# A change to a kernel

A Trainium2 kernel in Tile for eight cores. Each change is traced through the code before it is run; then its result is given, and at the end why.

## The reference

~~~python
import numpy as np
import jax
import jax.numpy as jnp
def _softmax(x, axis=-1):
    return jax.nn.softmax(x, axis=axis)
def _gelu(x):
    return jax.nn.gelu(x, approximate=True)
def _silu(x):
    return jax.nn.silu(x)
def _sigmoid(x):
    return jax.nn.sigmoid(x)
def _layernorm(x, axis=-1, eps=1e-05):
    m = jnp.mean(x, axis=axis, keepdims=True)
    v = jnp.var(x, axis=axis, keepdims=True)
    return (x - m) / jnp.sqrt(v + eps)
def _scatter_add(tgt, idx, src, axis=0):
    return tgt.at[idx].add(src)
def _segment_sum(src, seg, n):
    return jax.ops.segment_sum(src, seg, n)
kernel_name = 'mk_xattn_ffn_d1_seqx_r4_86066b'
def setup_float32(seed: int=0):
    np.random.seed(seed)
    _w = jnp.asarray
    def _rec_inputs():
        import jax
        import jax.numpy as jnp
        _rk = jax.random.key(0)
        x = 7.22e-05 + 1 * jax.random.normal(jax.random.fold_in(_rk, 1), (4, 512, 512), jnp.float32)
        _lenS = 512 - jax.random.randint(jax.random.fold_in(_rk, 7), (4,), 0, max(1, 512 // 4) + 1, jnp.int32)
        _lenS2 = 512 - jax.random.randint(jax.random.fold_in(_rk, 8), (4,), 0, max(1, 512 // 4) + 1, jnp.int32)
        _ctx_1024P = jax.random.normal(jax.random.fold_in(_rk, 11), (4, 16, 256), jnp.float32)
        _ctx_1024c = jax.random.dirichlet(jax.random.fold_in(_rk, 511), 0.3 * jnp.ones((16,), jnp.float32), (4, 512))
        _ctx_1024t = jnp.einsum('bsk,bkd->bsd', _ctx_1024c, _ctx_1024P)
        _ctx_1024t = _ctx_1024t * jax.lax.rsqrt(jnp.mean(jnp.square(_ctx_1024t)) + 1e-12) * 0.953939
        ctx_1024 = 2.81802e-05 + 1.00001 * (_ctx_1024t + 0.3 * jax.random.normal(jax.random.fold_in(_rk, 611), (4, 512, 256), jnp.float32))
        return (x, ctx_1024)
    x, ctx_1024 = _rec_inputs()
    def _L0_xattn_setup():
        import jax, jax.numpy as jnp
        import numpy as np
        key = jax.random.key(0)
        ks = jax.random.split(key, 6)
        B, L, N, C, D = (8, 128, 512, 256, 128)
        return {'teacher_logits': jax.random.normal(ks[0], (B, L, N), dtype=jnp.float32), 'teacher_features': jax.random.normal(ks[1], (B, N, C), dtype=jnp.float32), 'Wq': jax.random.normal(ks[2], (D, C), dtype=jnp.float32) * (1.0 / np.sqrt(C)), 'bq': jnp.zeros((D,), dtype=jnp.float32), 'Wk': jax.random.normal(ks[3], (D, C), dtype=jnp.float32) * (1.0 / np.sqrt(C)), 'bk': jnp.zeros((D,), dtype=jnp.float32)}
    _L0_xattn_all = _L0_xattn_setup()
    _L0_xattn_in = {k: v for k, v in _L0_xattn_all.items() if k in ('Wq', 'bq', 'Wk', 'bk')}
    del _L0_xattn_all
    def _L0_ffn_setup():
        import jax, jax.numpy as jnp
        import numpy as np
        EPS = 1e-08
        def _bit_quant(w):
            scale = jnp.maximum(jnp.mean(jnp.abs(w)), EPS)
            w_ternary = jnp.clip(jnp.round(w / scale), -1.0, 1.0)
            return w + jax.lax.stop_gradient(w_ternary - w)
        key = jax.random.key(0)
        k = jax.random.split(key, 5)
        emb, dff = (512, 2048)
        B, S = (4, 512)
        x = jax.random.normal(k[0], (B, S, emb), dtype=jnp.float32)
        w1 = jax.random.normal(k[1], (dff, emb), dtype=jnp.float32) * 0.02
        b1 = jax.random.normal(k[2], (dff,), dtype=jnp.float32) * 0.02
        w2 = jax.random.normal(k[3], (emb, dff), dtype=jnp.float32) * 0.02
        b2 = jax.random.normal(k[4], (emb,), dtype=jnp.float32) * 0.02
        return {'x': x, 'w1': w1, 'b1': b1, 'w2': w2, 'b2': b2}
    _L0_ffn_all = _L0_ffn_setup()
    _L0_ffn_in = {k: v for k, v in _L0_ffn_all.items() if k in ('w1', 'b1', 'w2', 'b2')}
    del _L0_ffn_all
    return {'x': x, 'ctx_1024': ctx_1024, 'L0_xattn_Wq': _L0_xattn_in['Wq'], 'L0_xattn_bq': _L0_xattn_in['bq'], 'L0_xattn_Wk': _L0_xattn_in['Wk'], 'L0_xattn_bk': _L0_xattn_in['bk'], 'L0_ffn_w1': _L0_ffn_in['w1'], 'L0_ffn_b1': _L0_ffn_in['b1'], 'L0_ffn_w2': _L0_ffn_in['w2'], 'L0_ffn_b2': _L0_ffn_in['b2']}
def reference_float32(x, ctx_1024, L0_xattn_Wq, L0_xattn_bq, L0_xattn_Wk, L0_xattn_bk, L0_ffn_w1, L0_ffn_b1, L0_ffn_w2, L0_ffn_b2):
    import jax
    import jax.numpy as jnp
    def _L0_xattn_ref(teacher_logits, teacher_features, Wq, bq, Wk, bk):
        import jax, jax.numpy as jnp
        import numpy as np
        query = jnp.einsum('bnc,dc->bnd', teacher_features, Wq) + bq
        key = jnp.einsum('bnc,dc->bnd', teacher_features, Wk) + bk
        energy = jnp.einsum('bnd,bmd->bnm', query, key)
        attention = jax.nn.softmax(energy, axis=-1)
        x_m = jnp.einsum('bln,bmn->blm', teacher_logits, attention)
        return x_m
    def _L0_ffn_ref(x, w1, b1, w2, b2):
        import jax, jax.numpy as jnp
        import numpy as np
        EPS = 1e-08
        def _bit_quant(w):
            scale = jnp.maximum(jnp.mean(jnp.abs(w)), EPS)
            w_ternary = jnp.clip(jnp.round(w / scale), -1.0, 1.0)
            return w + jax.lax.stop_gradient(w_ternary - w)
        w1q = _bit_quant(w1)
        w2q = _bit_quant(w2)
        h = jnp.einsum('bsd,fd->bsf', x, w1q) + b1
        h = jax.nn.gelu(h, approximate=False)
        return jnp.einsum('bsf,df->bsd', h, w2q) + b2
    x = x + _L0_xattn_ref(_layernorm(x, axis=-1), ctx_1024, L0_xattn_Wq, L0_xattn_bq, L0_xattn_Wk, L0_xattn_bk)
    x = x + _L0_ffn_ref(_layernorm(x, axis=-1), L0_ffn_w1, L0_ffn_b1, L0_ffn_w2, L0_ffn_b2)
    return x
_drawn_inputs = setup_float32
def setup_float32(seed=0):
    import zlib
    import numpy as np
    out = dict(_drawn_inputs(seed))
    spreads = {'L0_xattn_bq': (0.0, 0.1), 'L0_xattn_bk': (0.0, 2.0)}
    factors = {'L0_ffn_b1': 57.884, 'L0_ffn_b2': 64.0}
    for name, (base, spread) in spreads.items():
        noise = np.random.default_rng([zlib.crc32(name.encode()), seed]).standard_normal(out[name].shape)
        drawn = base * np.exp(spread * noise) if base else spread * noise
        out[name] = jnp.asarray(drawn.astype(out[name].dtype))
    for name, factor in factors.items():
        out[name] = (out[name] * factor).astype(out[name].dtype)
    return out
def setup_inputs():
    return {k: jnp.asarray(v).astype(jnp.bfloat16) for k, v in setup_float32(0).items()}
def reference(**inputs):
    out = reference_float32(**{k: v.astype(jnp.float32) for k, v in inputs.items()})
    return jax.tree.map(lambda v: v.astype(jnp.bfloat16), out)
~~~

## The kernel

This version passes the check below.

~~~python
from concourse import bass, mybir
from concourse.libnrt import PhysicalAddress, get_dma_mask_from_physical, logical_to_physical_core_id
from concourse.masks import make_identity
ALL = ("core_a", "core_b", "hbm")
BF = mybir.dt.bfloat16
F32 = mybir.dt.float32
ALU = mybir.AluOpType
ACTF = mybir.ActivationFunctionType
AX = mybir.AxisListType
ENG = mybir.EngineType
EPS = 1e-5
def input_shard_spec():
    return {
        "x": (("core_a", "core_b"), "hbm", None),
        "ctx_1024": (("core_a", "core_b"), None, None),
        "L0_ffn_w1": (ALL, None),
        "L0_ffn_w2": (None, ALL),
    }
def peer_phys(arm, rank):
    return logical_to_physical_core_id(arm.logical - arm.logical % 8 + rank, arm.node_id_4, trn_type="TRN2")
def route(arm, rank):
    phys = peer_phys(arm, rank)
    pa = PhysicalAddress.from_phys(phys, node_id=arm.node_id_4)
    return dict(pid=pa.pnc, routing_id=pa.rid, dma_engine_mask=get_dma_mask_from_physical(int(arm) % 128, phys))
def kernel(tc, ins, outs):
    nc = tc.nc
    G = [list(range(8))]
    x, ctx = ins["x"], ins["ctx_1024"]
    wq, wk = ins["L0_xattn_Wq"], ins["L0_xattn_Wk"]
    bq = ins["L0_xattn_bq"]
    w1, w2, b1, b2 = ins["L0_ffn_w1"], ins["L0_ffn_w2"], ins["L0_ffn_b1"], ins["L0_ffn_b2"]
    out = outs[0].rearrange("b s d -> (b s) d").rearrange("(r t p) d -> t p r d", t=2, p=128)
    V, A, P, T = nc.vector, nc.scalar, nc.gpsimd, nc.tensor
    CH = [(0, 0, 256), (0, 256, 512), (1, 0, 256), (1, 256, 512)]
    with tc.sbuf_pool(name="sb", bufs=1) as sb, tc.psum_pool(name="psw", bufs=1) as psw, tc.psum_pool(
        name="psz", bufs=2
    ) as psz, tc.psum_pool(name="ps", bufs=4) as psp, tc.manual_schedule():
        def bank(dt=F32):
            return psp.tile([128, 512 if dt == F32 else 1024], dt, name="bank", tag="bank")
        def zbank():
            return psz.tile([128, 512], F32, name="zbank", tag="zbank")
        def S(shape, dt, name):
            return sb.tile(shape, dt, name=name)
        c_sb, wqk = S([128, 4, 256], BF, "c_sb"), S([128, 2, 256], BF, "wqk")
        w1_sb, w2_sb, x_sb = S([128, 2, 512], BF, "w1_sb"), S([128, 4, 256], BF, "w2_sb"), S([128, 2, 512], BF, "x_sb")
        brow, bqs, b2_sb = S([16, 128], BF, "brow"), S([128, 1], BF, "bqs"), S([128, 512], BF, "b2_sb")
        zw = S([128, 128], BF, "zw")
        ident, nident = S([128, 128], BF, "ident"), S([128, 128], BF, "nident")
        scl = S([128, 128], F32, "scl")
        half = S([128, 2], F32, "half")
        tiny = S([128, 2], F32, "tiny")
        asum = [S([128, 1], F32, f"asum{w}") for w in range(2)]
        asall = [S([128, 8, 1], F32, f"asall{w}") for w in range(2)]
        W1 = [S([128, 8, 512], BF, f"W1_{j}") for j in range(2)]
        W2 = [S([128, 8, 512], BF, f"W2_{j}") for j in range(2)]
        aT = [S([128, 2, 4, 128], BF, f"aT{m}") for m in range(2)]
        ys = [S([128, 8, b - a], BF, f"ys{i}") for i, (t, a, b) in enumerate(CH)]
        A.dma_start(out=wqk[:, 0, :], in_=wq[:, :])
        A.dma_start(out=wqk[:, 1, :], in_=wk[:, :])
        cv = ctx[0].rearrange("(t p) c -> p t c", p=128)
        nc.sync.dma_start(out=c_sb[:, 0:2, :], in_=cv[:, 0:2, :])
        nc.sync.dma_start(out=c_sb[:, 2:4, :], in_=cv[:, 2:4, :])
        nc.sync.dma_start(out=x_sb[:], in_=x[0].rearrange("(t p) d -> p t d", p=128))
        nc.sync.dma_start(out=w1_sb[:], in_=w1.rearrange("(j p) d -> p j d", p=128))
        nc.sync.dma_start(out=w2_sb[:], in_=w2.rearrange("(o p) f -> p o f", p=128))
        nc.sync.dma_start(out=brow[:], in_=b1.rearrange("(t p) -> t p", p=128))
        nc.sync.dma_start(out=b2_sb[:], in_=b2.rearrange("(o p) -> o p", o=1).broadcast_to([128, 512]))
        V.memset(zw[:], 0.0)
        V.memset(tiny[:], 0.0)
        make_identity(nc, ident[:])
        P.dma_start(out=bqs[:], in_=bq.rearrange("(p o) -> p o", o=1))
        nel = 2048 * 512
        V.memset(scl[:], 0.5 / nel)
        V.memset(half[:], -0.5)
        V.tensor_scalar(out=nident[:], in0=ident[:], scalar1=-1.0, scalar2=None, op0=ALU.mult)
        A.activation(out=tiny[:, 1:2], in_=tiny[:, 0:1], func=ACTF.Exp)
        misc = psw.tile([128, 512], F32, name="misc")
        warm = psw.tile([128, 512], F32, name="warm")[:, 0:128]
        wkp, b1p = misc[:, 128:130], misc[:, 144:160]
        thp = [misc[:, 160:168], misc[:, 168:176]]
        def heat(n):
            for _ in range(n):
                T.matmul(warm, lhsT=zw[:], rhs=zw[:], start=True, stop=True)
        def tr(dst, src):
            T.transpose(out=dst, in_=src, identity=ident[:])
        with tc.collective(
            replica_groups=G,
            shared_outs=[t[:] for t in (*asall, *W1, *W2, *aT, *ys)],
            sems=9 + len(CH),
        ) as cc:
            s = cc.sems
            pat = "R p f -> S p R f"
            heat(19)
            ct = S([128, 2, 512], BF, "ct")
            ctp = bank(BF)
            ctv = ctp[:].rearrange("p (c n) -> p c n", c=2)
            def ctrans(h):
                for c in range(2):
                    for t in (2 * h, 2 * h + 1):
                        tr(ctv[:, c, t * 128 : (t + 1) * 128], c_sb[:, t, c * 128 : (c + 1) * 128])
                V.tensor_copy(out=ct[:, :, h * 256 : h * 256 + 256], in_=ctv[:, :, h * 256 : h * 256 + 256])
            ctrans(0)
            heat(1)
            mp, up = bank(), bank()
            msb = S([128, 2, 256], BF, "msb")
            for c in range(2):
                T.matmul(
                    mp[:, c * 256 : c * 256 + 256], lhsT=wqk[:, 0, c * 128 : (c + 1) * 128], rhs=wqk[:, 1, :],
                    start=True, stop=True,
                )
            A.copy(out=msb[:].rearrange("p c e -> p (c e)"), in_=mp[:])
            ctrans(1)
            heat(1)
            for c in range(2):
                T.matmul(
                    wkp[:, c : c + 1], lhsT=wqk[:, 1, c * 128 : (c + 1) * 128], rhs=bqs[:], start=True, stop=True
                )
            wkb = S([128, 2], F32, "wkb")
            V.tensor_copy(out=wkb[:], in_=wkp)
            heat(5)
            st = S([128, 2, 2, 6], F32, "st")
            mvx = S([128, 2, 2], F32, "mvx")
            V.bn_stats(out=st[:, 0, 0, :], in_=x_sb[:, 0, 0:256])
            V.bn_stats(out=st[:, 0, 1, :], in_=x_sb[:, 0, 256:512])
            for arm in tc.SwitchCoreId([ENG.PE]):
                h = arm.logical % 2
                for e_ in range(2):
                    for c in range(2):
                        T.matmul(
                            up[:, e_ * 256 : e_ * 256 + 256], lhsT=msb[:, c, e_ * 128 : (e_ + 1) * 128],
                            rhs=ct[:, c, h * 256 : h * 256 + 256], start=(c == 0), stop=(c == 1),
                        )
            junk = S([128, 1024], BF, "junk")
            def abs_sum(w, src):
                A.activation(out=junk[:], in_=src, func=ACTF.Abs, accum_out=asum[w][:])
            def exchange_sums(w):
                cc.remote_dma_broadcast_einops(asall[w][:], asum[w][:], remote_sem=s[w], repeat=pat)
                cc.wait_inc(s[w], 16, acquire=[asall[w][:]])
            uT = S([128, 2, 2, 128], BF, "uT")
            upv = up[:].rearrange("p (e m q) -> p m e q", e=2, m=2)
            V.bn_stats(out=st[:, 1, 0, :], in_=x_sb[:, 1, 0:256])
            for m in range(2):
                V.tensor_tensor(
                    out=uT[:, m], in0=upv[:, m],
                    in1=wkb[:].rearrange("p (e o) -> p e o", o=1).broadcast_to([128, 2, 128]), op=ALU.add,
                )
            V.bn_stats(out=st[:, 1, 1, :], in_=x_sb[:, 1, 256:512])
            abs_sum(0, w1_sb[:].rearrange("p j d -> p (j d)"))
            exchange_sums(0)
            xtp = bank(BF)
            xT = S([128, 4, 256], BF, "xT")
            for n in range(4):
                for t in range(2):
                    tr(xtp[:, n * 256 + t * 128 : n * 256 + (t + 1) * 128], x_sb[:, t, n * 128 : (n + 1) * 128])
            A.copy(out=xT[:].rearrange("p n l -> p (n l)"), in_=xtp[:])
            e = [zbank(), zbank()]
            for m in range(2):
                for c in range(2):
                    T.matmul(e[m][:], lhsT=uT[:, m, c, :], rhs=ct[:, c, :], start=(c == 0), stop=(c == 1))
            nmax, ssum, rsum = S([128, 2], F32, "nmax"), S([128, 2], F32, "ssum"), S([128, 2], F32, "rsum")
            pe_ = [S([128, 512], BF, f"pe{m}") for m in range(2)]
            pn = [S([128, 512], BF, f"pn{m}") for m in range(2)]
            pT = [S([128, 4, 128], BF, f"pT{m}") for m in range(2)]
            for m in range(2):
                V.tensor_reduce(out=nmax[:, m : m + 1], in_=e[m][:], axis=AX.X, op=ALU.max, negate=True)
                A.activation(
                    out=pe_[m][:], in_=e[m][:], func=ACTF.Exp, bias=nmax[:, m : m + 1], scale=1.0,
                    accum_out=ssum[:, m : m + 1],
                )
            abs_sum(1, w2_sb[:].rearrange("p o f -> p (o f)"))
            T.matmul(b1p, lhsT=brow[:], rhs=ident[0:16, 0:16], start=True, stop=True)
            b1T = S([128, 16], F32, "b1T")
            for t in range(2):
                V.bn_aggr(out=mvx[:, t, :], in_=st[:, t])
            vx, rx, sx = S([128, 2], F32, "vx"), S([128, 2], F32, "rx"), S([128, 2], F32, "sx")
            ex, nb = S([128, 2], F32, "ex"), S([128, 2], F32, "nb")
            V.tensor_scalar(out=vx[:], in0=mvx[:, :, 1], scalar1=EPS, scalar2=None, op0=ALU.add)
            P.tensor_tensor(out=rx[:], in0=vx[:], in1=half[:], op=ALU.pow)
            heat(14)
            th = [S([128, 1], F32, f"th{w}") for w in range(2)]
            def thresholds(w):
                T.matmul(thp[w], lhsT=scl[:], rhs=asall[w][:].rearrange("p r c -> p (r c)"), start=True, stop=True)
                tr_ = S([128, 1], F32, f"tr{w}")
                V.tensor_reduce(out=tr_[:], in_=thp[w], axis=AX.X, op=ALU.add)
                V.tensor_scalar(out=th[w][:], in0=tr_[:], scalar1=0.5e-8, scalar2=None, op0=ALU.max)
            def norm(m):
                V.reciprocal(out=rsum[:, m : m + 1], in_=ssum[:, m : m + 1])
                V.tensor_scalar(out=pn[m][:], in0=pe_[m][:], scalar1=rsum[:, m : m + 1], scalar2=None, op0=ALU.mult)
            ptp = bank(BF)
            def ptrans(m):
                for n in range(4):
                    tr(ptp[:, (m * 4 + n) * 128 : (m * 4 + n + 1) * 128], pn[m][:, n * 128 : (n + 1) * 128])
                V.tensor_copy(
                    out=pT[m][:].rearrange("p n m -> p (n m)"), in_=ptp[:, m * 512 : m * 512 + 512]
                )
            gl = [[S([128, 1024], BF, f"gl{w}{i}") for i in range(2)] for w in range(2)]
            q = [[S([128, 512], BF, f"q{w}_{j}") for j in range(2)] for w in range(2)]
            raw = [w1_sb[:].rearrange("p j d -> p (j d)"), w2_sb[:].rearrange("p o f -> p (o f)")]
            def qgt(w):
                V.tensor_scalar(out=gl[w][0][:], in0=raw[w], scalar1=th[w][:], scalar2=None, op0=ALU.is_gt)
            def qlt(w):
                V.tensor_scalar(
                    out=gl[w][1][:], in0=raw[w], scalar1=-1.0, scalar2=th[w][:], op0=ALU.mult, op1=ALU.is_gt
                )
            def qtrans(w, j):
                qp = bank()
                for k in range(4):
                    c0 = (j * 4 + k) * 128 if w == 0 else (k * 2 + j) * 128
                    for i, idn in enumerate((ident, nident)):
                        T.matmul(
                            qp[:, k * 128 : (k + 1) * 128], lhsT=gl[w][i][:, c0 : c0 + 128], rhs=idn[:],
                            start=(i == 0), stop=(i == 1),
                        )
                return qp
            def wsend(dst, src, sem):
                cc.remote_dma_broadcast_einops(dst[:], src[:], remote_sem=sem, repeat=pat)
                cc.wait_inc(sem, 16, acquire=[dst[:]])
            norm(0)
            thresholds(0)
            norm(1)
            ptrans(0)
            heat(4)
            ptrans(1)
            V.tensor_tensor(out=sx[:], in0=vx[:], in1=rx[:], op=ALU.mult)
            xs = [S([128, 512], BF, f"xs{t}") for t in range(2)]
            A.mul(out=xs[0][:], in_=x_sb[:, 0, :], mul=sx[:, 0:1])
            V.tensor_scalar(out=xs[1][:], in0=x_sb[:, 1, :], scalar1=sx[:, 1:2], scalar2=None, op0=ALU.mult)
            for arm in tc.SwitchCoreId([ENG.Pool]):
                me = arm.logical % 8
                for m in range(2):
                    dst = aT[m][:, me % 2]
                    cc.remote_dma(dst, pT[m][:], remote_sem=s[6 + m], local_sem=s[8], **route(arm, me ^ 1))
                    cc.remote_dma(dst, pT[m][:], remote_sem=s[6 + m], local_sem=s[8], **route(arm, me))
            for m in range(2):
                cc.wait_inc(s[6 + m], 32, acquire=[aT[m][:]])
            exchange_sums(1)
            qgt(0)
            qlt(0)
            heat(12)
            for j in range(2):
                qp = qtrans(0, j)
                A.copy(out=q[0][j][:], in_=qp[:])
                wsend(W1[j], q[0][j], s[2 + j])
            A.activation(out=tiny[:, 1:2], in_=tiny[:, 0:1], func=ACTF.Gelu)
            V.tensor_scalar(out=ex[:], in0=vx[:], scalar1=EPS, scalar2=None, op0=ALU.mult)
            V.tensor_tensor(out=nb[:], in0=mvx[:, :, 0], in1=rx[:], op=ALU.mult)
            V.tensor_copy(out=b1T[:], in_=b1p)
            heat(4)
            z = [zbank(), zbank()]
            stz = S([128, 2, 2, 6], F32, "stz")
            mvz, rz, nmz = S([128, 2, 2], F32, "mvz"), S([128, 2], F32, "rz"), S([128, 2], F32, "nmz")
            zc = [S([128, 512], BF, f"zc{t}") for t in range(2)]
            dz = [S([128, 128], BF, f"dz{t}") for t in range(2)]
            xnT = [S([128, 4, 128], BF, f"xnT{t}") for t in range(2)]
            def zview(t, m):
                return z[t][:].rearrange("p (h g c) -> p h g c", h=2, g=2)[:, :, m, :]
            def zmm(t, m):
                for n in range(4):
                    T.matmul(
                        zview(t, m), lhsT=xT[:, n, t * 128 : (t + 1) * 128], rhs=aT[m][:, :, n, :],
                        start=False, stop=(n == 3 and m == 1), skip_group_check=True,
                    )
            for t in range(2):
                T.matmul(z[t][:], lhsT=ident[:], rhs=xs[t][:], start=True, stop=False, skip_group_check=True)
            for t in range(2):
                zmm(t, 0)
            heat(3)
            for t in range(2):
                zmm(t, 1)
            def ln_head(t):
                if t == 0:
                    V.bn_stats(out=stz[:, t, 0, :], in_=z[t][:])
                V.bn_aggr(out=mvz[:, t, :], in_=stz[:, t, 0, :])
                V.tensor_tensor(out=rz[:, t : t + 1], in0=mvz[:, t, 1:2], in1=ex[:, t : t + 1], op=ALU.add)
                P.tensor_tensor(out=rz[:, t : t + 1], in0=rz[:, t : t + 1], in1=half[:, 0:1], op=ALU.pow)
                V.tensor_scalar(out=nmz[:, t : t + 1], in0=mvz[:, t, 0:1], scalar1=-1.0, scalar2=None, op0=ALU.mult)
                A.activation(out=zc[t][:], in_=z[t][:], func=ACTF.Identity, bias=nmz[:, t : t + 1], scale=1.0)
            def ln_tail(t):
                V.tensor_scalar(out=dz[t][:], in0=ident[:], scalar1=rz[:, t : t + 1], scalar2=None, op0=ALU.mult)
                heat(24 if t == 0 else 0)
                tp = bank()
                for k in range(4):
                    T.matmul(
                        tp[:, k * 128 : (k + 1) * 128], lhsT=zc[t][:, k * 128 : (k + 1) * 128], rhs=dz[t][:],
                        start=True, stop=True,
                    )
                o = xnT[t][:].rearrange("p k l -> p (k l)")
                if t == 0:
                    V.tensor_copy(out=o[:, 0:256], in_=tp[:, 0:256])
                    A.copy(out=o[:, 256:512], in_=tp[:, 256:512])
                else:
                    V.tensor_copy(out=o, in_=tp[:])
            ln_head(0)
            V.bn_stats(out=stz[:, 1, 0, :], in_=z[1][:])
            ln_tail(0)
            ln_head(1)
            thresholds(1)
            qgt(1)
            hT = S([128, 2, 16, 128], BF, "hT")
            def mm1(t, j, halves=(0, 1)):
                for g in halves:
                    hp = bank()
                    for i in range(4):
                        r = g * 4 + i
                        for k in range(4):
                            T.matmul(
                                hp[:, i * 128 : (i + 1) * 128], lhsT=W1[j][:, r, k * 128 : (k + 1) * 128],
                                rhs=xnT[t][:, k, :], start=(k == 0), stop=(k == 3),
                            )
                    for i in range(4):
                        r = g * 4 + i
                        A.activation(
                            out=hT[:, t, j * 8 + r, :], in_=hp[:, i * 128 : (i + 1) * 128], func=ACTF.Gelu,
                            bias=b1T[:, r * 2 + j : r * 2 + j + 1], scale=1.0,
                        )
            def mm2(c, j):
                t, a, b = CH[c]
                for r in range(8):
                    T.matmul(
                        y[c][:, 0 : b - a], lhsT=hT[:, t, j * 8 + r, :], rhs=W2[j][:, r, a:b],
                        start=(j == 0 and r == 0), stop=(j == 1 and r == 7),
                    )
            def addy(c):
                t, a, b = CH[c]
                V.tensor_add(out=ys[c][:, 0], in0=y[c][:, 0 : b - a], in1=x1b[:, t, a:b])
            def emit(cs):
                for arm in tc.SwitchCoreId([ENG.Pool, ENG.SP]):
                    me = arm.logical % 8
                    for c in cs:
                        t, a, b = CH[c]
                        if me:
                            cc.remote_dma(ys[c][:, me], ys[c][:, 0], remote_sem=s[9 + c], **route(arm, 0))
                        else:
                            n = sum(
                                get_dma_mask_from_physical(peer_phys(arm, r), int(arm) % 128).bit_count()
                                for r in range(1, 8)
                            )
                            cc.wait_inc(s[9 + c], n, acquire=[ys[c][:, 1:8]])
                            nc.sync.dma_start(out=out[t][:, :, a:b], in_=ys[c][:])
            def qsend(j):
                qp = qtrans(1, j)
                V.tensor_copy(out=q[1][j][:], in_=qp[:])
                wsend(W2[j], q[1][j], s[4 + j])
            mm1(0, 0, (0,))
            ln_tail(1)
            qlt(1)
            mm1(0, 0, (1,))
            qsend(0)
            mm1(1, 0, (0,))
            qsend(1)
            cc.wait_inc(s[8], 64, acquire_for_writing=[pT[0][:], pT[1][:]], block_collective=True)
            x1b = S([128, 2, 512], F32, "x1b")
            b2m = S([128, 2, 512], F32, "b2m")
            for t in range(2):
                V.tensor_scalar(
                    out=b2m[:, t, :], in0=b2_sb[:], scalar1=nb[:, t : t + 1], scalar2=None, op0=ALU.subtract
                )
                V.scalar_tensor_tensor(
                    out=x1b[:, t, :], in0=z[t][:], scalar=rx[:, t : t + 1], in1=b2m[:, t, :], op0=ALU.mult, op1=ALU.add
                )
            mm1(1, 0, (1,))
            mm1(0, 1)
            y = [zbank(), zbank()]
            mm2(0, 0)
            mm2(1, 0)
            mm1(1, 1, (0,))
            mm2(0, 1)
            addy(0)
            mm1(1, 1, (1,))
            mm2(1, 1)
            addy(1)
            emit((0, 1))
            y += [bank(), bank()]
            mm2(2, 0)
            mm2(2, 1)
            addy(2)
            mm2(3, 0)
            mm2(3, 1)
            addy(3)
            emit((2, 3))
~~~

## The check

Each version is built for the chip and then run in the instruction-level simulator with its race detector on. The run must end, and the outputs must be finite and agree with the reference within bounds. A version can fail by a data race, a semaphore race, a deadlock, NaN or inf, wrong values, a read of memory that it has not written, or a refusal by the build. The simulator fills memory that was never written with NaN and refuses most reads of bytes that still belong to an earlier tile. Tile gives a tile its slot at its first write; tiles of one tag take their slots in the order in which the code first writes them, while other ready work may be reordered; a deadlock over slots is found when the kernel is built.

## Change 1, to the kernel above

~~~diff
--- before.py
+++ after.py
@@ -32,13 +32,9 @@
     out = outs[0].rearrange("b s d -> (b s) d").rearrange("(r t p) d -> t p r d", t=2, p=128)
     V, A, P, T = nc.vector, nc.scalar, nc.gpsimd, nc.tensor
     CH = [(0, 0, 256), (0, 256, 512), (1, 0, 256), (1, 256, 512)]
-    with tc.sbuf_pool(name="sb", bufs=1) as sb, tc.psum_pool(name="psw", bufs=1) as psw, tc.psum_pool(
-        name="psz", bufs=2
-    ) as psz, tc.psum_pool(name="ps", bufs=4) as psp, tc.manual_schedule():
-        def bank(dt=F32):
-            return psp.tile([128, 512 if dt == F32 else 1024], dt, name="bank", tag="bank")
-        def zbank():
-            return psz.tile([128, 512], F32, name="zbank", tag="zbank")
+    with tc.sbuf_pool(name="sb", bufs=1) as sb, tc.psum_pool(name="ps", bufs=1) as psp, tc.manual_schedule():
+        def bank(i, dt=F32):
+            return psp.tile([128, 512 if dt == F32 else 1024], dt, name=f"bank{i}", tag=f"bank{i}")
         def S(shape, dt, name):
             return sb.tile(shape, dt, name=name)
         c_sb, wqk = S([128, 4, 256], BF, "c_sb"), S([128, 2, 256], BF, "wqk")
@@ -51,7 +47,8 @@
         tiny = S([128, 2], F32, "tiny")
         asum = [S([128, 1], F32, f"asum{w}") for w in range(2)]
         asall = [S([128, 8, 1], F32, f"asall{w}") for w in range(2)]
-        W1 = [S([128, 8, 512], BF, f"W1_{j}") for j in range(2)]
+        W1h = [S([128, 8, 256], BF, f"W1h_{i}") for i in range(2)]
+        W1 = [None, S([128, 8, 512], BF, "W1_1")]
         W2 = [S([128, 8, 512], BF, f"W2_{j}") for j in range(2)]
         aT = [S([128, 2, 4, 128], BF, f"aT{m}") for m in range(2)]
         ys = [S([128, 8, b - a], BF, f"ys{i}") for i, (t, a, b) in enumerate(CH)]
@@ -74,8 +71,8 @@
         V.memset(half[:], -0.5)
         V.tensor_scalar(out=nident[:], in0=ident[:], scalar1=-1.0, scalar2=None, op0=ALU.mult)
         A.activation(out=tiny[:, 1:2], in_=tiny[:, 0:1], func=ACTF.Exp)
-        misc = psw.tile([128, 512], F32, name="misc")
-        warm = psw.tile([128, 512], F32, name="warm")[:, 0:128]
+        misc = bank(7)
+        warm = bank(6)[:, 0:128]
         wkp, b1p = misc[:, 128:130], misc[:, 144:160]
         thp = [misc[:, 160:168], misc[:, 168:176]]
         def heat(n):
@@ -85,14 +82,14 @@
             T.transpose(out=dst, in_=src, identity=ident[:])
         with tc.collective(
             replica_groups=G,
-            shared_outs=[t[:] for t in (*asall, *W1, *W2, *aT, *ys)],
-            sems=9 + len(CH),
+            shared_outs=[t[:] for t in (*asall, *W1h, W1[1], *W2, *aT, *ys)],
+            sems=11 + len(CH),
         ) as cc:
             s = cc.sems
             pat = "R p f -> S p R f"
             heat(19)
             ct = S([128, 2, 512], BF, "ct")
-            ctp = bank(BF)
+            ctp = bank(0, BF)
             ctv = ctp[:].rearrange("p (c n) -> p c n", c=2)
             def ctrans(h):
                 for c in range(2):
@@ -100,24 +97,22 @@
                         tr(ctv[:, c, t * 128 : (t + 1) * 128], c_sb[:, t, c * 128 : (c + 1) * 128])
                 V.tensor_copy(out=ct[:, :, h * 256 : h * 256 + 256], in_=ctv[:, :, h * 256 : h * 256 + 256])
             ctrans(0)
-            heat(1)
-            mp, up = bank(), bank()
-            msb = S([128, 2, 256], BF, "msb")
+            heat(2)
+            ctrans(1)
+            mp, up = [bank(1), bank(2)], bank(3)
+            msb = [S([128, 256], BF, f"msb{c}") for c in range(2)]
             for c in range(2):
                 T.matmul(
-                    mp[:, c * 256 : c * 256 + 256], lhsT=wqk[:, 0, c * 128 : (c + 1) * 128], rhs=wqk[:, 1, :],
-                    start=True, stop=True,
-                )
-            A.copy(out=msb[:].rearrange("p c e -> p (c e)"), in_=mp[:])
-            ctrans(1)
-            heat(1)
+                    mp[c][:, 0:256], lhsT=wqk[:, 0, c * 128 : (c + 1) * 128], rhs=wqk[:, 1, :], start=True, stop=True
+                )
+                (A.copy, V.tensor_copy)[c](out=msb[c][:], in_=mp[c][:, 0:256])
             for c in range(2):
                 T.matmul(
                     wkp[:, c : c + 1], lhsT=wqk[:, 1, c * 128 : (c + 1) * 128], rhs=bqs[:], start=True, stop=True
                 )
             wkb = S([128, 2], F32, "wkb")
             V.tensor_copy(out=wkb[:], in_=wkp)
-            heat(5)
+            heat(4)
             st = S([128, 2, 2, 6], F32, "st")
             mvx = S([128, 2, 2], F32, "mvx")
             V.bn_stats(out=st[:, 0, 0, :], in_=x_sb[:, 0, 0:256])
@@ -127,7 +122,7 @@
                 for e_ in range(2):
                     for c in range(2):
                         T.matmul(
-                            up[:, e_ * 256 : e_ * 256 + 256], lhsT=msb[:, c, e_ * 128 : (e_ + 1) * 128],
+                            up[:, e_ * 256 : e_ * 256 + 256], lhsT=msb[c][:, e_ * 128 : (e_ + 1) * 128],
                             rhs=ct[:, c, h * 256 : h * 256 + 256], start=(c == 0), stop=(c == 1),
                         )
             junk = S([128, 1024], BF, "junk")
@@ -138,22 +133,21 @@
                 cc.wait_inc(s[w], 16, acquire=[asall[w][:]])
             uT = S([128, 2, 2, 128], BF, "uT")
             upv = up[:].rearrange("p (e m q) -> p m e q", e=2, m=2)
-            V.bn_stats(out=st[:, 1, 0, :], in_=x_sb[:, 1, 0:256])
             for m in range(2):
                 V.tensor_tensor(
                     out=uT[:, m], in0=upv[:, m],
                     in1=wkb[:].rearrange("p (e o) -> p e o", o=1).broadcast_to([128, 2, 128]), op=ALU.add,
                 )
-            V.bn_stats(out=st[:, 1, 1, :], in_=x_sb[:, 1, 256:512])
+            V.bn_stats(out=st[:, 1, 0, :], in_=x_sb[:, 1, 0:256])
             abs_sum(0, w1_sb[:].rearrange("p j d -> p (j d)"))
             exchange_sums(0)
-            xtp = bank(BF)
+            xtp = bank(4, BF)
             xT = S([128, 4, 256], BF, "xT")
             for n in range(4):
                 for t in range(2):
                     tr(xtp[:, n * 256 + t * 128 : n * 256 + (t + 1) * 128], x_sb[:, t, n * 128 : (n + 1) * 128])
             A.copy(out=xT[:].rearrange("p n l -> p (n l)"), in_=xtp[:])
-            e = [zbank(), zbank()]
+            e = [bank(0), bank(1)]
             for m in range(2):
                 for c in range(2):
                     T.matmul(e[m][:], lhsT=uT[:, m, c, :], rhs=ct[:, c, :], start=(c == 0), stop=(c == 1))
@@ -167,15 +161,9 @@
                     out=pe_[m][:], in_=e[m][:], func=ACTF.Exp, bias=nmax[:, m : m + 1], scale=1.0,
                     accum_out=ssum[:, m : m + 1],
                 )
-            abs_sum(1, w2_sb[:].rearrange("p o f -> p (o f)"))
+            V.bn_stats(out=st[:, 1, 1, :], in_=x_sb[:, 1, 256:512])
             T.matmul(b1p, lhsT=brow[:], rhs=ident[0:16, 0:16], start=True, stop=True)
             b1T = S([128, 16], F32, "b1T")
-            for t in range(2):
-                V.bn_aggr(out=mvx[:, t, :], in_=st[:, t])
-            vx, rx, sx = S([128, 2], F32, "vx"), S([128, 2], F32, "rx"), S([128, 2], F32, "sx")
-            ex, nb = S([128, 2], F32, "ex"), S([128, 2], F32, "nb")
-            V.tensor_scalar(out=vx[:], in0=mvx[:, :, 1], scalar1=EPS, scalar2=None, op0=ALU.add)
-            P.tensor_tensor(out=rx[:], in0=vx[:], in1=half[:], op=ALU.pow)
             heat(14)
             th = [S([128, 1], F32, f"th{w}") for w in range(2)]
             def thresholds(w):
@@ -186,13 +174,11 @@
             def norm(m):
                 V.reciprocal(out=rsum[:, m : m + 1], in_=ssum[:, m : m + 1])
                 V.tensor_scalar(out=pn[m][:], in0=pe_[m][:], scalar1=rsum[:, m : m + 1], scalar2=None, op0=ALU.mult)
-            ptp = bank(BF)
             def ptrans(m):
+                ptp = bank(2 + m, BF)
                 for n in range(4):
-                    tr(ptp[:, (m * 4 + n) * 128 : (m * 4 + n + 1) * 128], pn[m][:, n * 128 : (n + 1) * 128])
-                V.tensor_copy(
-                    out=pT[m][:].rearrange("p n m -> p (n m)"), in_=ptp[:, m * 512 : m * 512 + 512]
-                )
+                    tr(ptp[:, n * 128 : (n + 1) * 128], pn[m][:, n * 128 : (n + 1) * 128])
+                (V.tensor_copy, A.copy)[m](out=pT[m][:].rearrange("p n m -> p (n m)"), in_=ptp[:, 0:512])
             gl = [[S([128, 1024], BF, f"gl{w}{i}") for i in range(2)] for w in range(2)]
             q = [[S([128, 512], BF, f"q{w}_{j}") for j in range(2)] for w in range(2)]
             raw = [w1_sb[:].rearrange("p j d -> p (j d)"), w2_sb[:].rearrange("p o f -> p (o f)")]
@@ -202,8 +188,8 @@
                 V.tensor_scalar(
                     out=gl[w][1][:], in0=raw[w], scalar1=-1.0, scalar2=th[w][:], op0=ALU.mult, op1=ALU.is_gt
                 )
-            def qtrans(w, j):
-                qp = bank()
+            def qtrans(w, j, b):
+                qp = bank(b)
                 for k in range(4):
                     c0 = (j * 4 + k) * 128 if w == 0 else (k * 2 + j) * 128
                     for i, idn in enumerate((ident, nident)):
@@ -216,15 +202,16 @@
                 cc.remote_dma_broadcast_einops(dst[:], src[:], remote_sem=sem, repeat=pat)
                 cc.wait_inc(sem, 16, acquire=[dst[:]])
             norm(0)
-            thresholds(0)
             norm(1)
             ptrans(0)
-            heat(4)
+            for t in range(2):
+                V.bn_aggr(out=mvx[:, t, :], in_=st[:, t])
+            vx, rx, sx = S([128, 2], F32, "vx"), S([128, 2], F32, "rx"), S([128, 2], F32, "sx")
+            ex, nb = S([128, 2], F32, "ex"), S([128, 2], F32, "nb")
+            V.tensor_scalar(out=vx[:], in0=mvx[:, :, 1], scalar1=EPS, scalar2=None, op0=ALU.add)
+            P.tensor_tensor(out=rx[:], in0=vx[:], in1=half[:], op=ALU.pow)
+            heat(3)
             ptrans(1)
-            V.tensor_tensor(out=sx[:], in0=vx[:], in1=rx[:], op=ALU.mult)
-            xs = [S([128, 512], BF, f"xs{t}") for t in range(2)]
-            A.mul(out=xs[0][:], in_=x_sb[:, 0, :], mul=sx[:, 0:1])
-            V.tensor_scalar(out=xs[1][:], in0=x_sb[:, 1, :], scalar1=sx[:, 1:2], scalar2=None, op0=ALU.mult)
             for arm in tc.SwitchCoreId([ENG.Pool]):
                 me = arm.logical % 8
                 for m in range(2):
@@ -233,84 +220,105 @@
                     cc.remote_dma(dst, pT[m][:], remote_sem=s[6 + m], local_sem=s[8], **route(arm, me))
             for m in range(2):
                 cc.wait_inc(s[6 + m], 32, acquire=[aT[m][:]])
-            exchange_sums(1)
+            thresholds(0)
             qgt(0)
             qlt(0)
-            heat(12)
-            for j in range(2):
-                qp = qtrans(0, j)
+            V.tensor_tensor(out=sx[:], in0=vx[:], in1=rx[:], op=ALU.mult)
+            xs = [S([128, 512], BF, f"xs{t}") for t in range(2)]
+            for t in range(2):
+                V.tensor_scalar(out=xs[t][:], in0=x_sb[:, t, :], scalar1=sx[:, t : t + 1], scalar2=None, op0=ALU.mult)
+            heat(8)
+            def qsend1(j):
+                qp = qtrans(0, j, 4 + j)
                 A.copy(out=q[0][j][:], in_=qp[:])
-                wsend(W1[j], q[0][j], s[2 + j])
-            A.activation(out=tiny[:, 1:2], in_=tiny[:, 0:1], func=ACTF.Gelu)
+                if j == 0:
+                    for i in range(2):
+                        wsend(W1h[i], q[0][0][:, i * 256 : i * 256 + 256], s[9 + i])
+                else:
+                    wsend(W1[1], q[0][1], s[3])
             V.tensor_scalar(out=ex[:], in0=vx[:], scalar1=EPS, scalar2=None, op0=ALU.mult)
             V.tensor_tensor(out=nb[:], in0=mvx[:, :, 0], in1=rx[:], op=ALU.mult)
             V.tensor_copy(out=b1T[:], in_=b1p)
-            heat(4)
-            z = [zbank(), zbank()]
+            z = [[bank(0), bank(2)], [bank(1), bank(3)]]
             stz = S([128, 2, 2, 6], F32, "stz")
             mvz, rz, nmz = S([128, 2, 2], F32, "mvz"), S([128, 2], F32, "rz"), S([128, 2], F32, "nmz")
             zc = [S([128, 512], BF, f"zc{t}") for t in range(2)]
             dz = [S([128, 128], BF, f"dz{t}") for t in range(2)]
-            xnT = [S([128, 4, 128], BF, f"xnT{t}") for t in range(2)]
-            def zview(t, m):
-                return z[t][:].rearrange("p (h g c) -> p h g c", h=2, g=2)[:, :, m, :]
+            xnT = [[S([128, 2, 128], BF, f"xnT{t}{i}") for i in range(2)] for t in range(2)]
+            def mcols(ap, m):
+                return ap.rearrange("p (h g c) -> p h g c", h=2, g=2)[:, :, m, :]
+            def zv(t, m):
+                return z[t][m][:, 0:256].rearrange("p (h c) -> p h c", h=2)
             def zmm(t, m):
+                T.matmul(zv(t, m), lhsT=ident[:], rhs=mcols(xs[t][:], m), start=True, stop=False)
                 for n in range(4):
                     T.matmul(
-                        zview(t, m), lhsT=xT[:, n, t * 128 : (t + 1) * 128], rhs=aT[m][:, :, n, :],
-                        start=False, stop=(n == 3 and m == 1), skip_group_check=True,
-                    )
-            for t in range(2):
-                T.matmul(z[t][:], lhsT=ident[:], rhs=xs[t][:], start=True, stop=False, skip_group_check=True)
-            for t in range(2):
-                zmm(t, 0)
-            heat(3)
-            for t in range(2):
-                zmm(t, 1)
+                        zv(t, m), lhsT=xT[:, n, t * 128 : (t + 1) * 128], rhs=aT[m][:, :, n, :],
+                        start=False, stop=(n == 3),
+                    )
+            def bnz(t, m):
+                V.bn_stats(out=stz[:, t, m, :], in_=z[t][m][:, 0:256])
             def ln_head(t):
-                if t == 0:
-                    V.bn_stats(out=stz[:, t, 0, :], in_=z[t][:])
-                V.bn_aggr(out=mvz[:, t, :], in_=stz[:, t, 0, :])
+                V.bn_aggr(out=mvz[:, t, :], in_=stz[:, t])
                 V.tensor_tensor(out=rz[:, t : t + 1], in0=mvz[:, t, 1:2], in1=ex[:, t : t + 1], op=ALU.add)
                 P.tensor_tensor(out=rz[:, t : t + 1], in0=rz[:, t : t + 1], in1=half[:, 0:1], op=ALU.pow)
                 V.tensor_scalar(out=nmz[:, t : t + 1], in0=mvz[:, t, 0:1], scalar1=-1.0, scalar2=None, op0=ALU.mult)
-                A.activation(out=zc[t][:], in_=z[t][:], func=ACTF.Identity, bias=nmz[:, t : t + 1], scale=1.0)
+                for m in range(2):
+                    A.activation(
+                        out=mcols(zc[t][:], m), in_=zv(t, m), func=ACTF.Identity, bias=nmz[:, t : t + 1], scale=1.0
+                    )
             def ln_tail(t):
                 V.tensor_scalar(out=dz[t][:], in0=ident[:], scalar1=rz[:, t : t + 1], scalar2=None, op0=ALU.mult)
-                heat(24 if t == 0 else 0)
-                tp = bank()
+                heat(20 if t == 0 else 0)
+                tp = [bank(4), bank(5)]
                 for k in range(4):
                     T.matmul(
-                        tp[:, k * 128 : (k + 1) * 128], lhsT=zc[t][:, k * 128 : (k + 1) * 128], rhs=dz[t][:],
-                        start=True, stop=True,
-                    )
-                o = xnT[t][:].rearrange("p k l -> p (k l)")
-                if t == 0:
-                    V.tensor_copy(out=o[:, 0:256], in_=tp[:, 0:256])
-                    A.copy(out=o[:, 256:512], in_=tp[:, 256:512])
-                else:
-                    V.tensor_copy(out=o, in_=tp[:])
+                        tp[k // 2][:, k % 2 * 128 : (k % 2 + 1) * 128], lhsT=zc[t][:, k * 128 : (k + 1) * 128],
+                        rhs=dz[t][:], start=True, stop=True,
+                    )
+                for i in range(2):
+                    (V.tensor_copy if i == 0 or t == 1 else A.copy)(
+                        out=xnT[t][i][:].rearrange("p k l -> p (k l)"), in_=tp[i][:, 0:256]
+                    )
+            zmm(0, 0)
+            qsend1(0)
+            zmm(1, 0)
+            zmm(0, 1)
+            zmm(1, 1)
+            qsend1(1)
+            abs_sum(1, w2_sb[:].rearrange("p o f -> p (o f)"))
+            exchange_sums(1)
+            A.activation(out=tiny[:, 1:2], in_=tiny[:, 0:1], func=ACTF.Gelu)
+            bnz(0, 0)
+            bnz(1, 0)
+            bnz(0, 1)
             ln_head(0)
-            V.bn_stats(out=stz[:, 1, 0, :], in_=z[1][:])
+            bnz(1, 1)
             ln_tail(0)
             ln_head(1)
             thresholds(1)
             qgt(1)
             hT = S([128, 2, 16, 128], BF, "hT")
-            def mm1(t, j, halves=(0, 1)):
-                for g in halves:
-                    hp = bank()
-                    for i in range(4):
-                        r = g * 4 + i
-                        for k in range(4):
-                            T.matmul(
-                                hp[:, i * 128 : (i + 1) * 128], lhsT=W1[j][:, r, k * 128 : (k + 1) * 128],
-                                rhs=xnT[t][:, k, :], start=(k == 0), stop=(k == 3),
-                            )
-                    for i in range(4):
-                        r = g * 4 + i
+            def w1t(j, r, k):
+                if j == 0:
+                    return W1h[k // 2][:, r, k % 2 * 128 : (k % 2 + 1) * 128]
+                return W1[1][:, r, k * 128 : (k + 1) * 128]
+            def mm1(t, j, gs, banks, split=False):
+                hp = [bank(b) for b in banks]
+                for ks in ((0, 1), (2, 3)) if split else ((0, 1, 2, 3),):
+                    for i, g in enumerate(gs):
+                        for r in range(4):
+                            for k in ks:
+                                T.matmul(
+                                    hp[i][:, r * 128 : (r + 1) * 128], lhsT=w1t(j, g * 4 + r, k),
+                                    rhs=xnT[t][k // 2][:, k % 2, :], start=(k == 0 and (r == 0 or not split)), stop=(k == 3),
+                                    skip_group_check=True,
+                                )
+                for i, g in enumerate(gs):
+                    for q_ in range(4):
+                        r = g * 4 + q_
                         A.activation(
-                            out=hT[:, t, j * 8 + r, :], in_=hp[:, i * 128 : (i + 1) * 128], func=ACTF.Gelu,
+                            out=hT[:, t, j * 8 + r, :], in_=hp[i][:, q_ * 128 : (q_ + 1) * 128], func=ACTF.Gelu,
                             bias=b1T[:, r * 2 + j : r * 2 + j + 1], scale=1.0,
                         )
             def mm2(c, j):
@@ -329,25 +337,25 @@
                     for c in cs:
                         t, a, b = CH[c]
                         if me:
-                            cc.remote_dma(ys[c][:, me], ys[c][:, 0], remote_sem=s[9 + c], **route(arm, 0))
+                            cc.remote_dma(ys[c][:, me], ys[c][:, 0], remote_sem=s[11 + c], **route(arm, 0))
                         else:
                             n = sum(
                                 get_dma_mask_from_physical(peer_phys(arm, r), int(arm) % 128).bit_count()
                                 for r in range(1, 8)
                             )
-                            cc.wait_inc(s[9 + c], n, acquire=[ys[c][:, 1:8]])
+                            cc.wait_inc(s[11 + c], n, acquire=[ys[c][:, 1:8]])
                             nc.sync.dma_start(out=out[t][:, :, a:b], in_=ys[c][:])
-            def qsend(j):
-                qp = qtrans(1, j)
+            def qsend2(j, b):
+                qp = qtrans(1, j, b)
                 V.tensor_copy(out=q[1][j][:], in_=qp[:])
                 wsend(W2[j], q[1][j], s[4 + j])
-            mm1(0, 0, (0,))
+            mm1(0, 0, (0, 1), (6, 7), split=True)
             ln_tail(1)
             qlt(1)
-            mm1(0, 0, (1,))
-            qsend(0)
-            mm1(1, 0, (0,))
-            qsend(1)
+            mm1(1, 0, (0,), (5,))
+            qsend2(0, 4)
+            mm1(1, 0, (1,), (6,))
+            qsend2(1, 7)
             cc.wait_inc(s[8], 64, acquire_for_writing=[pT[0][:], pT[1][:]], block_collective=True)
             x1b = S([128, 2, 512], F32, "x1b")
             b2m = S([128, 2, 512], F32, "b2m")
@@ -355,22 +363,24 @@
                 V.tensor_scalar(
                     out=b2m[:, t, :], in0=b2_sb[:], scalar1=nb[:, t : t + 1], scalar2=None, op0=ALU.subtract
                 )
-                V.scalar_tensor_tensor(
-                    out=x1b[:, t, :], in0=z[t][:], scalar=rx[:, t : t + 1], in1=b2m[:, t, :], op0=ALU.mult, op1=ALU.add
-                )
-            mm1(1, 0, (1,))
-            mm1(0, 1)
-            y = [zbank(), zbank()]
+                for m in range(2):
+                    V.scalar_tensor_tensor(
+                        out=mcols(x1b[:, t, :], m), in0=zv(t, m), scalar=rx[:, t : t + 1],
+                        in1=mcols(b2m[:, t, :], m), op0=ALU.mult, op1=ALU.add,
+                    )
+            mm1(0, 1, (0,), (5,))
+            mm1(0, 1, (1,), (4,))
+            y = [bank(0), bank(2)]
             mm2(0, 0)
             mm2(1, 0)
-            mm1(1, 1, (0,))
+            mm1(1, 1, (0,), (6,))
             mm2(0, 1)
             addy(0)
-            mm1(1, 1, (1,))
+            mm1(1, 1, (1,), (5,))
             mm2(1, 1)
             addy(1)
             emit((0, 1))
-            y += [bank(), bank()]
+            y += [bank(1), bank(3)]
             mm2(2, 0)
             mm2(2, 1)
             addy(2)
~~~

### Trace

1. Hunks in order.
 - Three PSUM pools become one with `bufs=1` and tags `bank0`..`bank7`.
 - `W1[0]` splits into `W1h[0..1]`, each [128,8,256].
 - `misc` and `warm` become banks 7 and 6. `sems` goes from 13 to 15.
 - `ctp` takes bank 0, `mp` banks 1 and 2, `up` bank 3. `msb` is two tiles, the second copied on VectorE.
 - `xtp` takes bank 4, `e` banks 0 and 1. `abs_sum(1)`, `bn_aggr`, `rx`, `sx`, `thresholds(0)` and `exchange_sums(1)` move later.
 - `ptrans` uses banks 2 and 3, the second copied on ScalarE. `qtrans` takes a bank argument.
 - `z` becomes four half tiles in banks 0, 2, 1, 3. `xnT` is split and `tp` uses banks 4 and 5.
 - `mm1` takes banks and a `split` order. The output semaphores move to `s[11+c]`; `x1b` is built by halves; `y` uses banks 0, 2, 1, 3.

2. PSUM space. A float32 tile is 512×4 = 2048 B and a BF tile 1024×2 = 2048 B. Eight tags of one slot give 16 KiB, exactly eight banks.

3. Tile chains per tag, in order of first write.
 - Bank 0: `ctp`, `e[0]`, `z[0][0]`, `y[0]`. Bank 1: `mp[0]`, `e[1]`, `z[1][0]`, `y[2]`.
 - Bank 2: `mp[1]`, `ptp` m=0, `z[0][1]`, `y[1]`. Bank 3: `up`, `ptp` m=1, `z[1][1]`, `y[3]`.
 - Bank 4: `xtp`, `qp(0,0)`, `tp[0]` twice, `qp(1,0)`, `mm1(0,1,(1,))`.
 - Bank 5: `qp(0,1)`, `tp[1]` twice, `mm1(1,0,(0,))`, `mm1(0,1,(0,))`, `mm1(1,1,(1,))`.
 - Bank 6: `warm`, `mm1(0,0)` g=0, `mm1(1,0,(1,))`, `mm1(1,1,(0,))`.
 - Bank 7: `misc`, `mm1(0,0)` g=1, `qp(1,1)`.

4. Does any tile outlive the first write of its successor? `warm` is last written by `heat(20 if t == 0 else 0)` in `ln_tail(0)`; `ln_tail(1)`, which comes after `mm1(0, 0, (0, 1), (6, 7), split=True)`, calls `heat(0)`. `misc` is last used by `thresholds(1)`, whose matmul and reduce precede that `mm1`, and `b1T` is copied earlier still. For `z`, the last readers are the `x1b` instructions, placed before `mm2(0, 0)`. The old tile is finished in code before the new one in all these cases.

5. Could a slot wait close a cycle through the queues? TensorE order from the middle on: `zmm(0,0)`, `qtrans(0,0)`, three `zmm`, `qtrans(0,1)`, heats, `tp` for t=0, `thp[1]`, `mm1(0,0)`, `tp` for t=1, `mm1(1,0,(0,))`, `qtrans(1,0)`, `mm1(1,0,(1,))`, `qtrans(1,1)`. The `tp` for t=0 needs banks 4 and 5 emptied by the ScalarE copies in `qsend1`, which need only `qtrans`. `mm1(0,0)` needs bank 7, released by the VectorE reduce of `thp[1]`, which depends on `asum[1]`; ScalarE computes that right after the `q[0][1]` copy. `mm1(1,0,(0,))` needs VectorE's copy of `tp[1]`, placed in `ln_tail(1)` ahead of `qlt(1)`. `qtrans(1,1)` needs the Gelus of `mm1(0,0)`. `y[0]` needs `x1b`, behind VectorE's copy of `qp(1,1)`, whose matmuls come earlier on TensorE. Every edge points backward in code order.

6. Across cores, the sends run `asall[0]`, `aT`, `W1h[0]`, `W1h[1]`, `W1[1]`, `asall[1]`, `W2` and, from cores 1 to 7, `ys`. All cores follow the same order, and no send needs data from a later one: `pT` needs no thresholds, and `q[0]` needs `asall[0]`. The Pool `pow` for `rx` is ahead of the `aT` sends and needs only `vx`. No cycle between cores appears.

7. Semaphores. Indices used: 0, 1, 3, 4, 5, 6, 7, 8, 9, 10 and 11..14; the maximum of 14 fits 15. `s[2]` is idle. Each half of `W1h` has its own semaphore, so partial completions cannot mix; each broadcast still waits for 16. Both occurrences of `s[11 + c]` were renamed. `s[8]` still receives four sends, waited on at 64.

8. `W1h` contents. `q[0][0]` columns k·128 hold d-block k; columns 0..255 go to `W1h[0]` and 256..511 to `W1h[1]`. `w1t(0, r, 2)` reads `W1h[1][:, r, 0:128]`, block 2. Source [128,256] and destination [128,8,256] suit the pattern, and `src[:]` on a 2-D view keeps its shape. The bytes on SBUF are unchanged: 2×4096 against 8192.

9. Split accumulation in `mm1(0,0)`: is a group's partial sum lost? For `hp[0]`, r=0 k=0 has `start=True`; r=0 k=1 accumulates; r=1 k=0 has `start=False`. The Trainium skill's PSUM page says a first matmul clears the written bits over the whole 2 KiB bank on the quadrants it writes, and a later matmul without the flag overwrites where the bit is clear. So r=1..3 at k=0 overwrite stale heat or `misc` data, k=1 adds, and the second pass k=2, 3 adds with no second start. `hp[1]` has its own start at r=0. M is 128, so all quadrants are covered. In the unsplit form, each r finishes k=0..3 before the next start, which clears bits only. `skip_group_check=True` covers the interleaving.

10. `z` halves. `zmm(t,m)` starts with the identity times `mcols(xs[t])`, columns h·256+m·128+c, into 256 contiguous columns shown as [128,2,128]; the four `aT[m][:, :, n, :]` products have the same shape. `start=True` opens each bank and `stop` ends it. The identity activation writes back through the same `mcols`, so `zc` has its original column order. `x1b` does likewise with matching [128,2,128] operands and one PSUM tensor input.

11. Statistics. `bnz` fills `stz[:, t, 0]` and `stz[:, t, 1]` with 256 values each; all of t=0 is present before `ln_head(0)`, and `bnz(1, 1)` precedes `ln_head(1)`. `bn_aggr` on `stz[:, t]` has the [2,6] form already used for `st[:, t]`. `st[:, 1, 1]` is now written before its aggregation.

12. Moved reads. `vx` and `rx` precede `sx`, `ex` and `nb`; `xs` precedes `zmm`; `qgt(0)` and `qlt(0)` precede `qsend1(0)`; `th[1]` precedes `qgt(1)`. `thresholds(0)` starts a group in bank 7 while `b1p` is unread, but only bits are cleared and `b1p` data stays. The `xnT` halves: `tp[k//2]` columns k%2·128 match `xnT[t][k//2][:, k%2]`.

13. Engines. GpSimd gets no PSUM operand. The new copies from PSUM run on VectorE or ScalarE. Two engines reading parts of what was one tile now have separate banks (`mp`, `ptp`, `tp`), and Tile orders accesses within a tile.

14. Weighing. No ordering, slot or indexing fault was found. The riskiest new access is `mm1(0,0)` with one start per bank; `start=(k == 0 and (r == 0 or not split))` together with the whole-bank clear closes it. The forecast is that the check will pass.

Verdict before the run: it passes the check (chance of passing: 84 in 100).

### Result

The version passed the check.

## Why change 1 passed

A near version gave wrong values:

~~~text
AssertionError: relative error 2.873537e-01 > 2e-2
assert 0.28735367740767026 < 0.02
~~~

From that version to this one:

~~~diff
--- before.py
+++ after.py
@@ -312,5 +312,5 @@
                                 T.matmul(
                                     hp[i][:, r * 128 : (r + 1) * 128], lhsT=w1t(j, g * 4 + r, k),
-                                    rhs=xnT[t][k // 2][:, k % 2, :], start=(k == 0), stop=(k == 3),
+                                    rhs=xnT[t][k // 2][:, k % 2, :], start=(k == 0 and (r == 0 or not split)), stop=(k == 3),
                                     skip_group_check=True,
                                 )
~~~

The easiest place to break was `mm1(0, 0, (0, 1), (6, 7), split=True)`, which runs `k` 0 and 1 for all four `r` in a bank before any `k` 2 or 3. The deciding rule comes from the Trainium skill's PSUM page: a start clears the written-bits, not the data, of the whole 2 KiB bank on the quadrants written, and a matmul without a start overwrites where the bit is clear.

The passing line `start=(k == 0 and (r == 0 or not split))` gives one start per bank in the split call. There `r` 1 to 3 then find clear bits at `k` 0 and overwrite, and every later `k` adds.

The near version has `start=(k == 0)`. The start of each next `r` clears the bits that the previous `r` had set, so at `k` 2 the groups `r` 0, 1 and 2 overwrite their sums of `k` 0 and 1; only `r` 3 keeps all four terms. That is 6 of the 8 groups in the two banks, each finite but without half its contraction. This fits the relative error of 0.287 against 2e-2. The message names no instruction, but this expression is the only difference. `skip_group_check=True` stands in both versions. Neither version's run on a chip is shown: not run.

The trace in hindsight. The forecast was right. Step 9 decided it, and the near version confirms its reading of the start flag.

Step 9 is false in "r=1..3 at k=0 overwrite stale heat or `misc` data": `warm` is `bank(6)[:, 0:128]`, so heat wrote only the columns of `r` 0. The printed `misc` slices lie in columns 128 to 175, inside `r` 1 of bank 7. The conclusion stands.

Step 6 is false in "needs only `vx`": the `pow` also reads `half`, set early by `V.memset(half[:], -0.5)`.

The pass settles for the checker the slot-cycle doubts of steps 4 and 5, the cross-core order of step 6 and the counts of step 7.

To carry over. When a matmul loop is reordered so that several accumulation groups in one PSUM bank and quadrant are open at once, check that only the first matmul issued there carries a start (or, on trn2, that VectorE has set the region to 0 by a memset and no matmul carries a start), and that the groups use disjoint columns.
